# A change to a kernel

A Trainium2 kernel in raw Bass. Each change is traced through the code before it is run; then its result is given, and at the end why.

## The inputs

From the reference program:

~~~python
kernel_name = 'mk_perceiver_d2_seqx_r4_0c5ecc'
~~~

The reference program's inputs, by name, type and shape:

~~~text
x: float32 [16, 64, 256]
ctx_768: float32 [16, 1601, 192]
L0_xattn_wq: float32 [256, 256]
L0_xattn_bq: float32 [256]
L0_xattn_wk: float32 [192, 256]
L0_xattn_bk: float32 [256]
L0_xattn_wv: float32 [192, 256]
L0_xattn_bv: float32 [256]
L0_xattn_wo: float32 [256, 256]
L0_xattn_bo: float32 [256]
L0_attn_norm_w: float32 [256]
L0_attn_Wq: float32 [256, 1024]
L0_attn_Wkv: float32 [256, 1024]
L0_attn_Wout: float32 [512, 256]
L0_attn_q_gamma: float32 [16, 64]
L0_attn_k_gamma: float32 [8, 64]
L0_ffn_w1: float32 [256, 1024]
L0_ffn_b1: float32 [1024]
L0_ffn_w2: float32 [1024, 256]
L0_ffn_b2: float32 [256]
L1_xattn_Wq: float32 [256, 512]
L1_xattn_Wk: float32 [192, 512]
L1_xattn_Wv: float32 [192, 512]
L1_xattn_Wo: float32 [512, 256]
L1_xattn_bo: float32 [256]
L1_attn_t_k: float32 [256, 256]
L1_attn_t_v: float32 [256, 256]
L1_attn_t_q: float32 [256, 256]
L1_attn_W1: float32 [64, 256]
L1_attn_b1: float32 [64]
L1_attn_W2: float32 [256, 64]
L1_attn_b2: float32 [256]
L1_ffn_ln_gamma: float32 [256]
L1_ffn_ln_beta: float32 [256]
L1_ffn_router_w: float32 [8, 256]
L1_ffn_gate_up_w: float32 [8, 1536, 256]
L1_ffn_down_w: float32 [8, 256, 768]
L1_ffn_shared_gate_up_w: float32 [512, 256]
L1_ffn_shared_down_w: float32 [256, 256]
~~~

## The kernel

This version passes the check below. Parts that the changes do not touch are left out, as marked.

~~~python
from contextlib import ExitStack
import concourse.bass as bass
from concourse import mybir
F32 = mybir.dt.float32
F32R = mybir.dt.float32r
I32 = mybir.dt.int32
U32 = mybir.dt.uint32
ALU = mybir.AluOpType
ACT = mybir.ActivationFunctionType
AX = mybir.AxisListType
NB, NQ, D, DC, NK = 16, 64, 256, 192, 1601
NT = 8
# ... lines 13 to 18 left out
    def at(self, event=None, by=1):
        self.n += by
        if event is not None:
            self.value[event] = self.n
        return self.h
# ... lines 24 to 28 left out
    def then_inc(self, sem, by):
        return self
class Counting:
    def wait_ge(self, sem, value):
        return None
# ... lines 34 to 37 left out
    matmul = transpose = activation = copy = memset = tensor_copy = tensor_tensor = tensor_scalar = instruction
# ... lines 39 to 43 left out
    def wait_ge(self, sem, value):
        if value > 0 and self.met.get(id(sem), 0) < value:
            self.met[id(sem)] = value
            self.e.wait_ge(sem, value)
# ... lines 48 to 62 left out
def flat(v):
    return v.rearrange("p a b -> p (a b)")
# ... lines 65 to 69 left out
class Chip:
    def __init__(self, nc, d, out, ctx):
        self.nc, self.d, self.out, self.ctx, self.signals = nc, d, out, ctx, []
        self.ps = ctx.enter_context(nc.psum_tensor("ps", [128, 8, 512], F32))
# ... lines 74 to 96 left out
        self.dv, self.ac, self.po = self.sig("dve_own"), self.sig("act_own"), self.sig("pool_own")
# ... lines 98 to 113 left out
    def turn(self, e, out, v, k=128):
        return e.transpose(out, v, self.ident[0:k, 0:k])
# ... lines 116 to 145 left out
def turn_h_pe(c, e, w, tag, taken):
    n = 0
    for half in range(2):
        for k in range(2):
# ... lines 150 to 153 left out
            for i in range(4):
                m = c.turn(e, c.ps[:, n % 2, 128 * i:128 * i + 128], c.h[:, 4 * half + i, 128 * k:128 * k + 128])
            m.then_inc(c.hT_turned.at((tag, n)), 1)
            n += 1
def take_h_act(c, e, w, tag):
    for n in range(4):
        half, k = n // 2, n % 2
        w.wait_ge(*c.hT_turned((tag, n)))
        e.copy(c.hT[:, k, 512 * half:512 * half + 512], c.ps[:, n % 2, :]).then_inc(c.hT_act.at((tag, n)), 1)
def latents(c, first):
    nc, d, ps, hT = c.nc, c.d, c.ps, c.hT
    arena0, arenaR0 = first
    ar, arr = Carve(arena0), Carve(arenaR0)
# ... lines 167 to 182 left out
    N = 2 * NB
# ... lines 184 to 187 left out
    seen, m_made, m_turned, m_out = c.sig("seen"), c.sig("m_made"), c.sig("m_turned"), c.sig("m_out")
# ... lines 189 to 200 left out
    def has_val(s):
        return val(s)[0] < NB and val(s)[1] < 7
# ... lines 203 to 209 left out
    def at(*use):
        if use not in bank:
            bank[use] = len(bank) % 7
        return bank[use]
# ... lines 214 to 240 left out
    def splits(s):
        b, i = (s + 14) // 8, (s + 14) % 8
        return (b, i // 2) if i % 2 == 0 and 1 <= b < NB else None
    def sp(e, w):
# ... lines 245 to 262 left out
        w.wait_ge(*c.po("zeros"))
        e.dma_start(c.xs_d.rearrange("(i p) c -> p i c", p=128),
                    c.zeros[:, :].unsqueeze(1).broadcast_to([128, NS, D])).then_inc(c.zeroed.at("xs", 16), 16)
        for b in range(2, NB):
            load_raw(b)
    def pe(e, w):
# ... lines 269 to 305 left out
        def turn_h(i):
# ... lines 307 to 310 left out
            for j in range(4):
                a = c.turn(e, ps[:, bk, 128 * j:128 * j + 128], c.h[:, 4 * half + j, 128 * k:128 * k + 128])
# ... lines 313 to 323 left out
        def look_at(n, i):
# ... lines 325 to 327 left out
            for u in range(4):
                r, bk = slice(32 * u, 32 * u + 32), take("look", n, i, u)
                e.matmul(ps[:, bk, 0:real], flat(qd[n % 3])[r, :], K[n % 2][r, k.start:k.start + real],
                         start=True, stop=True).then_inc(seen.at((n, i)), 1)
                emptied[bk] = c.maxed((n, i, u))
        def turn_m(n):
            w.wait_ge(*m_made(n))
            bk = take("m", n)
            c.turn(e, ps[:, bk, 0:128], mR.bitcast(F32)).then_inc(m_turned.at(n), 1)
            emptied[bk] = m_out(n)
        def scores(n, s):
# ... lines 339 to 346 left out
            for t in range(T):
                k = slice(128 * (G0[s] + t), 128 * (G0[s] + t) + 128)
                for u in range(4):
                    r = slice(32 * u, 32 * u + 32)
                    a = e.matmul(ps[:, use[u], 128 * t:128 * t + 128], K[n % 2][r, k], flat(qd[n % 3])[r, :],
# ... lines 352 to 489 left out
    def act(e, w):
        def split(b, i):
# ... lines 492 to 497 left out
            e.copy(c1h[b % 2][:, k], raw1[b % 2][:, k]).then_inc(c.split_hi.at((x0, b, i, 1)), 1)
            e.copy(c2[b % 2][:, k], raw2[b % 2][:, k]).then_inc(c.split_hi.at((x0, b, i)), 1)
        def keys(n, i):
# ... lines 501 to 505 left out
            e.activation(K[n % 2][:, k.start:k.start + real], ps[:, at("k", n, i), 0:real], ACT.Identity,
                         bias=c.bkc[:, n % 2:n % 2 + 1]).then_inc(k_out.at((n, i)), 1)
        def vals(b, p):
# ... lines 509 to 512 left out
            e.copy(flat(V[b % 2][0:r, ts, :]), ps[0:r, at("v", b, p), 0:256 * nt]).then_inc(v_out.at((b, p)), 1)
        def turn_m(n):
# ... lines 515 to 517 left out
            e.copy(mT[n % 2], ps[:, at("m", n), 0:128]).then_inc(m_out.at(n), 1)
# ... lines 519 to 528 left out
        for k in ("wk", "wv"):
            w.wait_ge(*c.in_wkv("wv"))
            e.copy(wh[k], W[k]).then_inc(w_hi.at(k), 1)
# ... lines 532 to 537 left out
        for i in range(4):
            half, k = i // 2, i % 2
            w.wait_ge(*c.hT_turned((x0, i)))
            e.copy(hT[:, k, 512 * half:512 * half + 512], ps[:, at("h", i), :]).then_inc(c.hT_act.at((x0, i)), 1)
# ... lines 542 to 552 left out
    def pool(e, w):
        def split(b, i):
            k = slice(400 * i, 400 * i + 400 + (i == 3))
            w.wait_ge(*c.split_hi((x0, b, i, 1)))
            e.tensor_tensor(c1l[b % 2][:, k], raw1[b % 2][:, k], c1h[b % 2][:, k], ALU.subtract).then_inc(c.po.at(), 1)
            w.wait_ge(*c.split_hi((x0, b, i)))
            w.wait_ge(*c.po.now())
# ... lines 560 to 582 left out
        e.memset(c.zeros[:, :], 0.0).then_inc(c.po.at("zeros"), 1)
# ... lines 584 to 605 left out
    def ctx_done(w):
        w.wait_ge(*k_made((N - 1, 3)))
        w.wait_ge(*v_made((NB - 1, 6)))
    return pe, dve, act, pool, sp, ended, ctx_done
def selfattn(c, m, ended):
    d, ps, psf, hT = c.d, c.ps, c.psf, c.hT
# ... lines 612 to 614 left out
    ar, ah = Carve(m.sa), Carve(flat(c.h[:, :, :]))
# ... lines 616 to 622 left out
    at = Carve(m.sat)
# ... lines 624 to 639 left out
    def pe(e, w):
# ... lines 641 to 656 left out
        def turn_q(t):
# ... lines 658 to 660 left out
            for i in range(8):
                p = c.turn(e, psf[:, 128 * i:128 * i + 128], flat(qk[:, t, 2 * i:2 * i + 2, :]))
            p.then_inc(q_turn.at(t), 1)
            emptied[0] = emptied[1] = q_take(t)
        def turn_k(t):
            w.wait_ge(*k_unit(t))
            w.wait_ge(*emptied[2])
            for i in range(4):
                p = c.turn(e, ps[:, 2, 128 * i:128 * i + 128], flat(qk[:, t, 16 + 2 * i:18 + 2 * i, :]))
# ... lines 670 to 684 left out
        def output(t):
# ... lines 686 to 689 left out
            for u in range(2):
                w.wait_ge(*masked((t, u)))
                for i in range(4):
                    h = 2 * i + u
                    for b in range(2):
                        n = slice(64 * b, 64 * b + 64)
                        p = e.matmul(ps[:, 4 + 2 * b + h // 4, 128 * (h % 4):128 * (h % 4) + 65],
                                     flat(E[t % 2][n, 8 * u + 2 * i:8 * u + 2 * i + 2, :]), vx[n, t, h, :], start=True, stop=True)
# ... lines 698 to 701 left out
        def fold(t):
# ... lines 703 to 705 left out
            for b in range(2):
                for k in range(4):
                    p = e.matmul(ps[:, 3, 128 * k + 64 * b:128 * k + 64 * b + 64], flat(o1[:, 8 * b + 2 * k:8 * b + 2 * k + 2, :]),
# ... lines 709 to 813 left out
    def act(e, w):
        def split_w(i, j):
# ... lines 816 to 818 left out
            e.copy(hi[:, :, u], v[:, :, u]).then_inc(w_hi.at(2 * i + j), 1)
        def project(t):
# ... lines 821 to 826 left out
            e.copy(vx[:, t, :, 0:64], ps[:, bank(t, 3), :].rearrange("p (a c) -> p a c", c=64)).then_inc(v_out.at(t), 1)
# ... lines 828 to 831 left out
        def take_k(t):
# ... lines 833 to 835 left out
            e.copy(flat(kTs[t % 2]), ps[:, 2, :]).then_inc(k_take.at(t), 1)
        def scores(t):
# ... lines 838 to 840 left out
            for u in range(2):
                Eh = flat(E[t % 2][:, 8 * u:8 * u + 8, :])
# ... lines 843 to 845 left out
        def finish(t):
# ... lines 847 to 849 left out
            e.copy(flat(oT), ps[:, 3, :]).then_inc(c.a_out.at((sa, t)), 1)
# ... lines 851 to 855 left out
        for half in range(2):
            u = slice(512 * half, 512 * half + 512)
            w.wait_ge(*c.hT_dve((sa, 2 * half + 1)))
            e.copy(hTh[:, :, u], hT[:, :, u]).then_inc(h_hi.at(half), 1)
# ... lines 860 to 898 left out
def ffn(c, m, ended):
    d, ps = c.d, c.ps
# ... lines 901 to 953 left out
    def act(e, w):
        ended(w)
        w.wait_ge(*c.in_ff("f_w2"))
        e.copy(w1h, m.fw1).then_inc(w_hi.at("w1"), 1)
        e.copy(w2h, m.fw2).then_inc(w_hi.at("w2"), 1)
        norm_act(c, e, w, ff)
        for n in range(4):
            half, k = n // 2, n % 2
            w.wait_ge(*c.hT_turned((ff, n)))
            e.copy(hTh[:, k, 512 * half:512 * half + 512], ps[:, n % 2, :]).then_inc(c.hT_act.at((ff, n)), 1)
        for n in range(16):
# ... lines 965 to 968 left out
            e.activation(gs[n % 2], ps[:, 2 + n % 4, :], ACT.Gelu, bias=c.b1c[:, f:f + 1]).then_inc(gelu.at(n), 1)
            w.wait_ge(*gelu(n))
            e.copy(gTh[:, f, 512 * half:512 * half + 512], gs[n % 2]).then_inc(g_hi.at(n), 1)
# ... lines 972 to 986 left out
def xattn(c, m, ended):
    d, ps, hT, W = c.d, c.ps, c.hT, m.X1
# ... lines 989 to 992 left out
    aw, ar, arr = Carve(m.wsb), Carve(m.arena), Carve(m.arenaR)
# ... lines 994 to 1007 left out
    N = NP * NB
# ... lines 1009 to 1011 left out
    def raw1(b):
        return flat(c.h[:, :, :])[:, 0:NK] if b else P
# ... lines 1014 to 1021 left out
    def asks(n):
        b = n // NP + 1
        return b // 2 if n % NP == 0 and b < NB and b % 2 == 0 else None
    def sp(e, w):
# ... lines 1026 to 1047 left out
        for b in range(2, NB):
            load_raw(b)
            load_cn(b)
    def pe(e, w):
# ... lines 1052 to 1063 left out
        def absorb(b, g):
            qs = flat(qbd[b % 2][:, g * hpg:(g + 1) * hpg, :])
# ... lines 1066 to 1072 left out
        def turn_p(n, g):
# ... lines 1074 to 1077 left out
            for t in range(4 * g, min(4 * g + 4, KT)):
                k = 128 if t < 12 else KL
                p = c.turn(e, ps[0:k, bank, 128 * (t % 4):128 * (t % 4) + 128], P[:, 128 * t:128 * t + k])
# ... lines 1081 to 1114 left out
        def turn(n):
            w.wait_ge(*c.o_norm((x1, n)))
            w.wait_ge(*bank7[0])
            c.turn(e, ps[:, 7, 0:128], On[n % 2][:, 0:128])
            c.turn(e, ps[:, 7, 128:256], On[n % 2][:, 64:192]).then_inc(c.o_turned.at((x1, n)), 1)
            bank7[0] = o_take(n)
# ... lines 1121 to 1136 left out
        for n in range(N + 2):
# ... lines 1138 to 1154 left out
            if n >= 2:
                turn(n - 2)
# ... lines 1157 to 1162 left out
            if n < N and b + 1 < NB:
# ... lines 1164 to 1167 left out
    def dve(e, w):
# ... lines 1169 to 1182 left out
        def p_low(n, g):
            k, u = (128, 512) if g < 3 else (KL, 128)
            hi, lo = [flat(v[0:k, 4 * g:4 * g + u // 128, :]) for v in (PTh, PTl)]
# ... lines 1186 to 1202 left out
        def turn(n):
            b, j = n // NP, n % NP
            k = slice(64 * (b % 2), 64 * (b % 2) + 64)
            w.wait_ge(*c.o_turned((x1, n)))
            if b >= 2:
                w.wait_ge(*va_made((b // 2 - 1, j)))
            e.tensor_copy(oBA[:, j, :, k], ps[:, 7, 64:192].rearrange("p (a q) -> p a q", a=2)).then_inc(o_take.at(), 1)
            e.tensor_copy(oM[0:64, j, k], ps[0:64, 7, 0:64]).then_inc(o_take.at(), 1)
            e.tensor_copy(oM[64:128, j, k], ps[64:128, 7, 192:256]).then_inc(o_take.at(n), 1)
# ... lines 1212 to 1229 left out
        for n in range(N + 2):
# ... lines 1231 to 1249 left out
            if n >= 2:
                turn(n - 2)
            if n < N and b + 1 < NB:
# ... lines 1253 to 1257 left out
    def act(e, w):
        def split(b, i):
# ... lines 1260 to 1264 left out
            e.copy(c1h[a][:, k], raw1(b)[:, k]).then_inc(c.split_hi.at((x1, b, i, 1)), 1)
            e.copy(c2[a][:, k], raw2[:, k]).then_inc(c.split_hi.at((x1, b, i)), 1)
        def absorb(b, g):
# ... lines 1268 to 1271 left out
            e.copy(qh[:, :, k], ps[:, 7, 0:2 * NH].rearrange("p (a c) -> p a c", c=NH)).then_inc(qa_hi.at((b, g)), 1)
        def p_high(n, g):
# ... lines 1274 to 1277 left out
            e.copy(flat(PTh[0:k, 4 * g:4 * g + u // 128, :]), ps[0:k, 4 + g % 2, 0:u]).then_inc(c.p_hi.at((x1, n, g)), 1)
        def head_values(tile, g):
# ... lines 1280 to 1282 left out
            e.copy(aT[:, g, :], ps[:, 7, 0:128]).then_inc(c.a_out.at((x1, tile, g)), 1)
        ended(w)
        norm_act(c, e, w, x1)
        for i in range(4):
            split(0, i)
        take_h_act(c, e, w, x1)
        for g in range(G):
            absorb(0, g)
        for n in range(N + 2):
            b, j = n // NP, n % NP
            if 1 <= n <= N:
                p_high(n - 1, 0)
                p_high(n - 1, 1)
                p_high(n - 1, 2)
                p_high(n - 1, 3)
            if n < N:
                w.wait_ge(*c.maxed((x1, n)))
                if n:
                    w.wait_ge(*c.p_turned((x1, n - 1, 3)))
                else:
                    w.wait_ge(*c.split_lo((x1, 0, 3)))
                    w.wait_ge(*c.split_hi((x1, 0, 3)))
                e.activation(P[:, 0:1200].rearrange("p (a b) -> p a b", b=400), ps[:, 0:3, 0:400], ACT.Exp,
                             bias=mx[n % 2]).then_inc(c.exp_a.at((x1, n)), 1)
                e.activation(P[:, 1200:NK], ps[:, 3, 0:401], ACT.Exp, bias=mx[n % 2]).then_inc(c.exp_b.at((x1, n)), 1)
                if b + 1 < NB:
                    split(b + 1, j)
            if has_values(n):
                head_values(*has_values(n))
            if n < N and b + 1 < NB:
                absorb(b + 1, j)
    def pool(e, w):
        def split(b, i):
            a, k = b % 2, piece(i)
            w.wait_ge(*c.split_hi((x1, b, i, 1)))
            e.tensor_tensor(c1l[a][:, k], raw1(b)[:, k], c1h[a][:, k], ALU.subtract).then_inc(c.split_lo.at((x1, b, i)), 1)
        def blockdiag(b):
            i = b % 2
            v = qT[b // 2 % 2][:, :, 64 * i:64 * i + 64]
            w.wait_ge(*c.q_out((x1, b // 2)))
            if b >= 2:
                w.wait_ge(*absorbed((b - 2, G - 1)))
            w.wait_ge(*c.in_const("small"))
            for g in range(G):
                a = e.tensor_tensor(qbd[i][:, g * hpg:(g + 1) * hpg, :], v[:, g, :].unsqueeze(1).broadcast_to([128, hpg, 64]),
                                    c.mask1.unsqueeze(2).broadcast_to([128, hpg, 64]), ALU.mult)
                a.then_inc(c.q_diag.at((x1, b) if g == G - 1 else None), 1)
        def split_keys(b, i):
            o = cN[b % 2]
            w.wait_ge(*in_cn(b))
            if b >= 2:
                w.wait_ge(*c.summed((x1, (b - 1) * NP - 1)))
            t0, t1 = (0, 4, 7, 10)[i], (4, 7, 10, 12)[i]
            for k, t in [(128, slice(t0, t1))] + ([(KL, slice(12, 13))] if i == 3 else []):
                e.tensor_copy(o[0:k, t, 0:192], rawn[0:k, t, :]).then_inc(c.po.at(), 1)
                w.wait_ge(*c.po.now())
                a = e.tensor_tensor(o[0:k, t, 194:386], rawn[0:k, t, :], o[0:k, t, 0:192], ALU.subtract)
                a.then_inc(cn_made.at((b, i)), 1)
        ended(w)
        for i in range(4):
            split(0, i)
        blockdiag(0)
        w.wait_ge(*c.in_bias[2]("in"))
        w.wait_ge(*c.normed((x1, NT - 1)))
        e.tensor_tensor(c.x[:, :, :], c.x[:, :, :], c.biasb[:, :].unsqueeze(1).broadcast_to([128, NT, D]),
                        ALU.add).then_inc(c.biased.at(x1), 1)
        for n in range(N):
            b, j = n // NP, n % NP
            if j == 0 and b + 1 < NB:
                blockdiag(b + 1)
            if n == 0:
                for i in range(4):
                    split_keys(0, i)
            if b + 1 < NB:
                split(b + 1, j)
                split_keys(b + 1, j)
    def over(w):
        w.wait_ge(*c.projected((x1, NT - 1)))
        w.wait_ge(*c.dv(("moments", x1, NT - 1)))
        w.wait_ge(*c.a_out((x1, NT - 1, G - 1)))
        w.wait_ge(*cn_made((NB - 1, 3)))
    return pe, dve, act, pool, sp, over
def memory(c, m, ended):
# ... lines 1366 to 1380 stand in the diff
    b1s, tb2 = [c.tb1, ar(64, 1)], c.tb2
    tt = "tt"
    C = 0.001 * 2.0 / (NQ * D)
    C0 = 0.3989422804014327
    in_t, in_p, diff = c.sig("in_t"), c.sig("in_p"), c.sig("diff")
    made, taken_act, taken_dve = c.sig("t_made"), c.sig("t_act"), c.sig("t_dve")
    gram_made, gram_out = c.sig("gram_made"), c.sig("gram_out")
    pre, acted, slope = c.sig("pre"), c.sig("acted"), c.sig("slope")
    u_act, u_pool, parts = c.sig("u_act"), c.sig("u_pool"), c.sig("parts")
    turned_h, h_taken = c.sig("turned_h"), c.sig("h_taken")
    rec, res_t, res_turned, res = c.sig("rec"), c.sig("res_t"), c.sig("res_turned"), c.sig("res")
    gb1 = c.sig("gb1")
    dhid, dact, gW2, gW1, gW2T = c.sig("dhid"), c.sig("dact"), c.sig("gW2"), c.sig("gW1"), c.sig("gW2T")
    updated, e_biased, q_biased = c.sig("updated"), c.sig("e_biased"), c.sig("q_biased")
    ans = c.sig("ans")
    turned = c.sig("t_turned")
    def taken(n):
        return taken_act(n) if n % 2 else taken_dve(n)
    def inputs_done(w):
        w.wait_ge(*taken(19))
        w.wait_ge(*taken(18))
    def cols(t):
        return slice(64 * t, 64 * t + 64)
    def both(t):
        return slice(0 if t < NB else 1, 2 if t else 1)
    def span(t):
        return slice(64 * both(t).start, 64 * both(t).stop)
    def U(t):
        return ps[0:64, t % 2, :]
    def sp(e, w):
# ... lines 1411 to 1417 stand in the diff
        for i in range(8):
            e.dma_start(m.gu[:, 3072 * i:3072 * i + 3072], d["m_gu"][i].rearrange("p a b -> p (a b)")).then_inc(m.in_gu.at(i, 16), 16)
    def pe(e, w):
        ended(w)
        turn_h_pe(c, e, w, tt, c.hT_act)
        n = 0
        for V in (tk, tq, wd):
            for k2 in range(2):
                for half in range(2):
                    w.wait_ge(*c.hT_act((tt, 3)))
                    w.wait_ge(*in_t("t_q"))
                    w.wait_ge(*diff("in"))
                    if n >= 4:
                        w.wait_ge(*taken(n - 4))
                    mm(e, ps[:, n % 4, :], [(V[:, k, 128 * k2:128 * k2 + 128], hT[:, k, 512 * half:512 * half + 512])
                                            for k in range(2)]).then_inc(made.at(n), 1)
                    n += 1
        for b in range(0, NB, 2):
            w.wait_ge(*taken(n - 4))
            w.wait_ge(*taken(2))
            w.wait_ge(*taken(3))
            for i in range(2):
                for k in range(2):
                    p = c.turn(e, ps[0:64, n % 4, 256 * i + 128 * k:256 * i + 128 * k + 128], zq[k][:, 0, cols(b + i)])
            p.then_inc(made.at(n), 1)
            n += 1
        w.wait_ge(*taken(6))
        w.wait_ge(*taken(7))
        for j in range(4):
            for i in range(4):
                t, s = 4 * j + i + 1, both(4 * j + i + 1)
                for k in range(2):
                    p = e.matmul(ps[0:64, 4 + j, 128 * i + 64 * s.start:128 * i + 128].rearrange("p (a b) -> p a b", b=64),
                                 zq[k][:, 0, cols(t - 1)], zq[k][:, s, cols(t)], start=(k == 0), stop=(k == 1))
            p.then_inc(gram_made.at(j), 1)
        def first(t):
            if t >= 2:
                w.wait_ge(*u_act(("out", t - 2)))
                w.wait_ge(*updated(("W1", t - 2)))
            o = U(t)[:, span(t)].rearrange("p (a b) -> p a b", b=64)
            for k in range(2):
                p = e.matmul(o, W1T[:, k, :], zq[k][:, both(t), cols(t)], start=(k == 0), stop=(t == 0 and k == 1))
            if t == 0:
                p.then_inc(pre.at(0), 1)
        def correct(t):
            w.wait_ge(*dact(t - 1))
            a = span(t).start
            e.matmul(U(t)[:, a:128], da, gram[:, t - 1, a:128], start=False, stop=True).then_inc(pre.at(t), 1)
            if t < NB:
                w.wait_ge(*h_taken(t - 1))
                e.matmul(ps[0:64, 2, 128:129], da, minus, start=True, stop=True).then_inc(gb1.at(t), 1)
        def grad_W2T(t):
            w.wait_ge(*res(t))
            w.wait_ge(*h_taken(t))
            if t:
                w.wait_ge(*updated(("W2T", t - 1)))
            e.matmul(ps[0:64, 6, 0:256], hs[t % 2][:, 64:128], dr, start=True, stop=True).then_inc(gW2T.at(t), 1)
        def grad_W1(t):
            for k in range(2):
                p = e.matmul(ps[:, 4, 64 + 64 * k:128 + 64 * k], z[:, t, 128 * k:128 * k + 128], da, start=True, stop=True)
            p.then_inc(gW1.at(t), 1)
        def second(t):
            w.wait_ge(*acted(t))
            if t:
                w.wait_ge(*updated(("W2T", t - 1)))
                w.wait_ge(*res_t(t - 1))
            if t >= 2:
                w.wait_ge(*ans(t - 2))
            for k in range(2):
                p = e.matmul(ps[:, 3, 128 * k + span(t).start:128 * k + span(t).stop], W2T[:, 128 * k:128 * k + 128], hg[:, span(t)],
                             start=True, stop=True)
            p.then_inc(rec.at(t), 1)
        def grad_W2(t):
            if t:
                w.wait_ge(*updated(("W2", t - 1)))
            for k in range(2):
                p = e.matmul(ps[:, 7, 64 * k:64 * k + 64], dr[:, 128 * k:128 * k + 128], hs[t % 2][:, 64:128], start=True, stop=True)
            p.then_inc(gW2.at(t), 1)
        def turn_hidden(t):
            w.wait_ge(*slope(t))
            if t:
# ... lines 1499 to 1505 stand in the diff
                w.wait_ge(*updated(("W2", t - 1)))
                w.wait_ge(*updated(("W1", t - 1)))
            mm(e, ps[0:64, 4, 0:64], [(drT[:, k, :], W2[:, k, :]) for k in range(2)]).then_inc(dhid.at(t), 1)
        def turn_res(t):
            if t:
                w.wait_ge(*res(t - 1))
            for k in range(2):
                p = c.turn(e, ps[0:64, 5, 128 * k:128 * k + 128], drT[:, k, :])
            p.then_inc(res_turned.at(t), 1)
        inputs_done(w)
        w.wait_ge(*c.in_const("small"))
# ... lines 1517 to 1522 stand in the diff
                correct(t)
                grad_W2T(t - 1)
                if t < NB:
                    grad_W2(t - 1)
            second(t)
            if t < NB:
                if t:
                    grad_W1(t - 1)
                turn_hidden(t)
                back(t)
                turn_res(t)
                first(t + 1)
        w.wait_ge(*ans(NB - 1))
        for t in range(NT):
            if t >= 2:
                w.wait_ge(*c.x_new((tt, t - 2)))
            for k in range(2):
                p = c.turn(e, ps[:, t % 2, 128 * k:128 * k + 128], zq[k][:, 1, 64 + 128 * t:192 + 128 * t])
            p.then_inc(turned.at(t), 1)
    def places(n):
        if n < 8:
            o = 64 * (n // 4) + 512 * (n % 2)
# ... lines 1545 to 1551 stand in the diff
        def bias_1(t):
            w.wait_ge(*gb1(t))
            w.wait_ge(*u_act(("out", t - 1)))
            if t >= 2:
                w.wait_ge(*updated(("b1", t - 1)))
            e.tensor_tensor(b1s[t % 2], b1s[1 - t % 2], ps[0:64, 2, 128:129], ALU.add).then_inc(updated.at(("b1", t)), 1)
# ... lines 1558 to 1564 stand in the diff
            w.wait_ge(*u_pool(("safe", t)))
            e.tensor_tensor(rc, us, de, ALU.mult).then_inc(c.dv.at(), 1)
            w.wait_ge(*u_pool(("bell", t)))
            e.scalar_tensor_tensor(ph, th, 1.0, uu, ALU.add, ALU.mult).then_inc(c.dv.at(), 1)
            w.wait_ge(c.dv.h, c.dv.n - 1)
            e.reciprocal(rc, rc).then_inc(c.dv.at(), 1)
            w.wait_ge(*u_pool(("part", t)))
            w.wait_ge(c.dv.h, c.dv.n - 1)
            e.scalar_tensor_tensor(ph, ph, C0, nd, ALU.mult, ALU.add).then_inc(c.dv.at(), 1)
            w.wait_ge(*c.dv.now())
            e.tensor_tensor(sl, ph, rc, ALU.mult).then_inc(slope.at(t), 1)
        def answer(t):
            w.wait_ge(*rec(t + 1))
            w.wait_ge(*q_biased(t))
            for k in range(2):
                p = e.tensor_tensor(zq[k][:, 1, cols(t + 1)], ps[:, 3, 128 * k + 64:128 * k + 128], qb_[t % 2][:, k, :], ALU.add)
                p.then_inc(ans.at(t if k else None), 1)
        ended(w)
# ... lines 1583 to 1589 stand in the diff
            e.tensor_copy(dst, src).then_inc(taken_dve.at(n), 1)
# ... lines 1591 to 1605 stand in the diff
                update(flat(W2), ps[:, 7, 0:128], "W2", t - 1)
            w.wait_ge(*rec(t))
            w.wait_ge(*e_biased(t))
            if t:
                w.wait_ge(*res_turned(t - 1))
            e.tensor_tensor(drT, ps[:, 3, 0:256].rearrange("p (a c) -> p a c", c=128)[:, :, 0:64], eb, ALU.add).then_inc(res_t.at(t), 1)
            if t:
                w.wait_ge(*gW1(t - 1))
                update(flat(W1T), ps[:, 4, 64:192], "W1", t - 1)
# ... lines 1615 to 1621 stand in the diff
            if t:
# ... lines 1623 to 1629 stand in the diff
            w.wait_ge(*turned(t))
            e.tensor_tensor(c.x[:, t, :], ps[:, t % 2, 0:256], c.x[:, t, :], ALU.add).then_inc(c.x_new.at((tt, t)), 1)
            w.wait_ge(*c.x_new((tt, t)))
            moments(c, e, w, tt, t)
    def act(e, w):
        ended(w)
        norm_act(c, e, w, tt)
        take_h_act(c, e, w, tt)
        for n in range(1, 20, 2):
            dst, src = places(n)
            w.wait_ge(*made(n))
            e.copy(dst, src).then_inc(taken_act.at(n), 1)
        w.wait_ge(*c.in_const("small"))
        for t in range(NB + 1):
            b1 = b1s[(t - 1) % 2] if t else b1s[0]
# ... lines 1645 to 1651 stand in the diff
                w.wait_ge(*u_act(("sq", t)))
                e.activation(th, sq, ACT.Tanh, scale=-0.25).then_inc(u_act.at(("tanh", t)), 1)
# ... lines 1654 to 1666 stand in the diff
        for t in range(NB):
            w.wait_ge(*u_act(("sq", t)))
            e.tensor_scalar(m1, sq, 1e-24, 2e-12, ALU.is_lt, ALU.mult).then_inc(u_pool.at(("tiny", t)), 1)
            w.wait_ge(*u_act(("out", t)))
            w.wait_ge(*u_pool(("tiny", t)))
            e.tensor_tensor(us, u, m1, ALU.add).then_inc(u_pool.at(("safe", t)), 1)
            w.wait_ge(*u_pool(("safe", t)))
            e.tensor_tensor(uu, u, us, ALU.mult).then_inc(u_pool.at(("bell", t)), 1)
            w.wait_ge(*parts(t))
            e.tensor_tensor(nd, nu, de, ALU.mult).then_inc(u_pool.at(("part", t)), 1)
            w.wait_ge(*updated(("b2", t)))
            if t + 1 < NB:
                bias_e(t + 1)
            if t >= 2:
                w.wait_ge(*ans(t - 2))
            for k in range(2):
                p = e.tensor_tensor(qb_[t % 2][:, k, :], zq[k][:, 1, cols(t + 1)], tb2[:, k:k + 1].broadcast_to([128, 64]), ALU.add)
                p.then_inc(q_biased.at(t if k else None), 1)
    def over(w):
        w.wait_ge(*turned(NT - 1))
        w.wait_ge(*c.dv(("moments", tt, NT - 1)))
        w.wait_ge(*acted(NB))
        w.wait_ge(*q_biased(NB - 1))
    return pe, dve, act, pool, sp, over
def moe(c, m, ended):
    d, ps, hT, x = c.d, c.ps, c.hT, c.x
    gu, dn, sgu, sdn, rw = m.gu, m.dn, m.sgu, m.sdn, m.rw
    ar = Carve(m.rest)
    xs = [ar(128, 256) for _ in range(3)]
    XT = [ar(128, 2, 128) for _ in range(2)]
    ar2 = Carve(m.rest, ar.off)
    sT, sgs = ar2(128, 2, 512), [ar2(128, 512) for _ in range(2)]
    a_, aT = [ar(128, 768) for _ in range(2)], [ar(128, 6, 128) for _ in range(2)]
    sg = [ar(128, 256) for _ in range(3)]
    yS = [ar(128, 256) for _ in range(2)]
    lg, pr, oh1, oh2, tmp, M, base, slot = [ar(128, NT, 8) for _ in range(8)]
    cnt, nt, start, end = [ar(128, 8) for _ in range(4)]
    pos = ar(128, 16)
    v1, v2, f_, g1, g2 = [ar(128, NT) for _ in range(5)]
    texp = ar(128, NS)
    cmp_ = ar(128, 512)
    ipos, itu, itd = m.irest[:, 0:16], m.irest[0:1, 16:16 + NS], m.irest[0:1, 40:40 + NS]
    mcc = Carve(m.mc)
    tri, ones, lt, k128, iota = mcc(128, 128), mcc(128, 128), mcc(128, 8, 8), mcc(128, 8), mcc(128, NS)
    yg = [gu[:, 256 * i:256 * i + 256] for i in range(16)]
    mo = "mo"
    in_dn, scattered = c.sig("in_dn"), c.sig("scattered")
    in_xs, out_ys, in_yg = [c.sig(f"in_xs{i}") for i in range(3)], [c.sig(f"out_ys{i}") for i in range(2)], [c.sig(f"in_yg{i}") for i in range(NT)]
    routed, routing, prob = c.sig("routed"), c.sig("routing"), c.sig("prob")
    sh_up, sh_silu, sh_act, sh_down = c.sig("sh_up"), c.sig("sh_silu"), c.sig("sh_act"), c.sig("sh_down")
    b_turned, b_taken, g_made, silu = c.sig("b_turned"), c.sig("b_taken"), c.sig("g_made"), c.sig("silu")
    a_made, a_turned, a_taken, y_made, y_out = c.sig("a_made"), c.sig("a_turned"), c.sig("a_taken"), c.sig("y_made"), c.sig("y_out")
    def b3(v):
        return v.unsqueeze(2).broadcast_to([128, NT, 8])
    def store(e, t0, t1):
        e.dma_start(c.out.rearrange("(t b) n c -> (b n) t c", b=2)[:, t0:t1, :], x[:, t0:t1, :]).then_inc(m.stored.at(t1, 16), 16)
    def sp(e, w):
        def load_block(i):
            w.wait_ge(*scattered(15))
            if i >= 3:
                w.wait_ge(*b_turned(i - 3))
            e.dma_start(xs[i % 3], c.xs_d[128 * i:128 * i + 128, :]).then_inc(in_xs[i % 3].at(i, 16), 16)
        def store_y(i):
            w.wait_ge(*y_out(i))
            e.dma_start(c.ys_d[128 * i:128 * i + 128, :], yS[i % 2]).then_inc(out_ys[i % 2].at(i, 16), 16)
        ended(w)
        for i in range(8):
            e.dma_start(dn[:, 1536 * i:1536 * i + 1536], d["m_dn"][i].rearrange("p a b -> p (a b)")).then_inc(in_dn.at(i, 16), 16)
        for i in range(3):
            load_block(i)
        for i in range(NS):
            if i + 3 < NS:
                load_block(i + 3)
            if i:
                store_y(i - 1)
        store_y(NS - 1)
        w.wait_ge(*c.x_new((mo, 4)))
        store(e, 0, 5)
        w.wait_ge(*c.x_new((mo, 6)))
        store(e, 5, 7)
# ... lines 1747 to 1749 left out
    def pe(e, w):
# ... lines 1751 to 1767 left out
        def turn_block(i):
            w.wait_ge(*in_xs[i % 3](i))
            w.wait_ge(*emptied[6])
            for k in range(2):
                p = c.turn(e, ps[:, 6, 128 * k:128 * k + 128], xs[i % 3][:, 128 * k:128 * k + 128])
# ... lines 1773 to 1787 left out
        def turn_a(i):
            for n, b in ((4, 3), (2, 4)):
# ... lines 1790 to 1792 left out
                for f in range(n):
                    p = c.turn(e, ps[:, b, 128 * f:128 * f + 128], a_[i % 2][:, 128 * (f0 + f):128 * (f0 + f) + 128])
# ... lines 1795 to 1819 left out
        e.matmul(ps[:, 7, 0:64], tri, flat(M), start=True, stop=True)
        e.matmul(ps[:, 7, 64:128], ones, flat(M), start=True, stop=True).then_inc(routed.at("ranks"), 1)
# ... lines 1822 to 1974 left out
    def act(e, w):
# ... lines 1976 to 1987 left out
        def turn_a(i):
            for n, b in ((4, 3), (2, 4)):
# ... lines 1990 to 1993 left out
                e.copy(flat(aT[i % 2][:, f0:f0 + n, :]), ps[:, b, 0:128 * n]).then_inc(a_taken.at((i, b)), 1)
# ... lines 1995 to 2029 left out
def program(nc, d, out):
    ctx = ExitStack()
    with ctx:
# ... lines 2033 to 2060 left out
        m.rest = c.sb("rest", [128, 6800])
# ... lines 2062 to 2097 left out
        def sync(e, w):
            x0_sp(e, w)
            ctx_done(w)
            for dst, k in ((m.aWq, "a_wq"), (m.aWkv, "a_wkv"), (m.aWout, "a_wout")):
                e.dma_start(dst, d[k]).then_inc(c.in_sa.at(k, 16), 16)
            x0_over(w)
            for dst, k in ((m.fw1, "f_w1"), (m.fw2, "f_w2")):
                e.dma_start(dst, d[k]).then_inc(c.in_ff.at(k, 16), 16)
# ... lines 2106 to 2110 left out
        for engine in (tensor, vector, scalar, gpsimd, sync):
# ... lines 2112 to 2130 left out
def layout(np, i):
    a = {k: np.asarray(v) for k, v in i.items()}
    C = np.ascontiguousarray
# ... lines 2134 to 2136 left out
    r["ctxT"] = C(a["ctx_768"].transpose(0, 2, 1))
# ... lines 2138 to 2146 left out
    def col(v, n):
        return C(v.reshape(n, 128).T)
    def rows(w, n):
        return C(w.reshape(n, 128, w.shape[1]).transpose(1, 0, 2))
# ... lines 2151 to 2158 left out
    r["tb1"] = C(a["L1_attn_b1"].reshape(64, 1))
# ... lines 2160 to 2167 left out
    for k in ("wk", "wv"):
        r["x0_" + k] = C(twice(a["L0_xattn_" + k].T).reshape(256, 2, 128).transpose(2, 1, 0))
# ... lines 2170 to 2181 left out
    r["x1_wv"] = C(np.stack([second[:128], first[64:], np.concatenate([first[:64], second[128:]], 0)], 2))
    r["x1_wo"] = rows(a["L1_xattn_Wo"], 4)
    for k in "kvq":
        r["t_" + k] = rows(C(a["L1_attn_t_" + k].T), 2)
    r["t_W1T"] = rows(C(a["L1_attn_W1"].T), 2)
    r["t_W2T"] = C(a["L1_attn_W2"].T)
    r["t_W2"] = rows(a["L1_attn_W2"], 2)
    r["m_rw"] = rows(C(a["L1_ffn_router_w"].T), 2)
    g = a["L1_ffn_gate_up_w"].transpose(0, 2, 1).reshape(8, 2, 128, 2, 3, 256)
    r["m_gu"] = C(g.transpose(0, 2, 1, 4, 3, 5).reshape(8, 128, 2, 1536))
# ... lines 2192 to 2194 left out
    r["mc"] = C(np.concatenate(rows_, 1).astype(f))
    r["m_dn"] = C(a["L1_ffn_down_w"].transpose(0, 2, 1).reshape(8, 6, 128, 256).transpose(0, 2, 1, 3))
    r["m_sgu"] = rows(C(a["L1_ffn_shared_gate_up_w"].T), 2)
    r["m_sdn"] = rows(C(a["L1_ffn_shared_down_w"].T), 2)
    r["tb1"] = np.concatenate([r["tb1"]] * 2, 0)
    names = ("par", "parq", "mask1", "fold", "bq", "bkc", "bvc", "eord", "normw", "qg", "kg", "b1c", "tb1", "tb2", "lng", "lnb")
    r["small"] = C(np.concatenate([r.pop(n) for n in names], 1))
# ... lines 2202 to 2213 left out
~~~

## The check

Each version is built for the chip and then run in the instruction-level simulator with its race detector on. The run must end, and the outputs must be finite and agree with the reference within bounds. A version can fail by a data race, a semaphore race, a deadlock, NaN or inf, wrong values, a read of memory that it has not written, or a refusal by the build. The simulator fills memory that was never written with NaN and refuses most reads of bytes that still belong to an earlier tile. The race detector takes semaphore waits and drains, with what follows from them, as order. Queue order serves between TensorE's matmuls and transposes, except in the row-tile case below; on another engine it does not order a compute instruction's write after an earlier compute instruction's read, whatever the distance. It also counts as data races, when nothing orders them, two engines on one PSUM bank and 32-partition quadrant, reads included; two matmuls from different row tiles of one tiling mode into one bank and quadrant; and two Pool instructions in which different Q7 cores both read or both write the same 16 partitions, the cores being counted from each operand's start partition. A wait on an engine's compute instruction covers its earlier compute instructions. Most reads of SBUF or PSUM bytes last written under another tensor's name are refused, padding included.

## Change 1, to the kernel above

~~~diff
--- before.py
+++ after.py
@@ -1366,15 +1366,15 @@
     d, ps, hT = c.d, c.ps, c.hT
     ar = Carve(m.third)
     tk, tv, tq = ar(128, 2, 256), ar(128, 2, 256), ar(128, 2, 256)
-    W1T, W2T, W2 = ar(128, 2, 64), ar(64, 256), ar(128, 2, 64)
+    W1T, W2T, W2 = ar(128, 2, 64), ar(128, 256), ar(128, 2, 64)
     zq = [ar(128, 2, 1088) for _ in range(2)]
     eT = ar(128, 2, 1024)
-    z = ar(64, NB, 256)
+    z = ar(128, NB, 256)
     wd = ar(128, 2, 256)
-    gram, minus = ar(64, NB, 128), ar(64, 1)
-    hg, sl, da, dr = ar(64, 128), ar(64, 64), ar(64, 64), ar(64, 256)
+    gram, minus = ar(128, NB, 128), ar(128, 1)
+    hg, sl, da, dr = ar(128, 128), ar(64, 64), ar(128, 64), ar(128, 256)
     u, sq, th, m1, us, uu, nu, nd, de, ph, rc = [ar(64, 64) for _ in range(11)]
-    hs = [ar(64, 128) for _ in range(2)]
+    hs = [ar(128, 128) for _ in range(2)]
     drT, eb = ar(128, 2, 64), ar(128, 2, 64)
     qb_ = [ar(128, 2, 64) for _ in range(2)]
     gb2 = ar(128, 2)
@@ -1411,7 +1411,7 @@
         ended(w)
         for dst, k in ((tk, "t_k"), (tv, "t_v"), (tq, "t_q")):
             e.dma_start(dst, d[k]).then_inc(in_t.at(k, 16), 16)
-        for dst, k in ((W1T, "t_W1T"), (W2T, "t_W2T"), (W2, "t_W2")):
+        for dst, k in ((W1T, "t_W1T"), (W2T[0:64], "t_W2T"), (W2, "t_W2")):
             e.dma_start(dst, d[k]).then_inc(in_p.at(k, 16), 16)
         for dst, k in ((m.sgu, "m_sgu"), (m.sdn, "m_sdn"), (m.rw, "m_rw"), (m.mc, "mc")):
             e.dma_start(dst, d[k]).then_inc(m.in_shared.at(k, 16), 16)
@@ -1499,7 +1499,7 @@
                 w.wait_ge(*h_taken(t - 1))
                 w.wait_ge(*updated(("b1", t)))
             c.turn(e, ps[0:64, 2, 0:64], sl, 64)
-            c.turn(e, ps[0:64, 2, 64:128], hg[:, 0:64], 64).then_inc(turned_h.at(t), 1)
+            c.turn(e, ps[0:64, 2, 64:128], hg[0:64, 0:64], 64).then_inc(turned_h.at(t), 1)
         def back(t):
             w.wait_ge(*res_t(t))
             if t:
@@ -1517,6 +1517,7 @@
         w.wait_ge(*in_p("t_W2"))
         w.wait_ge(*gram_out(3))
         w.wait_ge(*c.dv("gram pad"))
+        w.wait_ge(*c.po("rest"))
         first(0)
         for t in range(NB + 1):
             if t:
@@ -1545,7 +1546,7 @@
             return zq[n // 2 % 2][:, n // 4, o:o + 512], ps[:, n % 4, :]
         if n < 12:
             return eT[:, n // 2 % 2, 512 * (n % 2):512 * (n % 2) + 512], ps[:, n % 4, :]
-        return flat(z[:, 2 * (n - 12):2 * (n - 12) + 2, :]), ps[0:64, n % 4, :]
+        return flat(z[0:64, 2 * (n - 12):2 * (n - 12) + 2, :]), ps[0:64, n % 4, :]
     def dve(e, w):
         def update(dst, src, what, t):
             e.scalar_tensor_tensor(dst, src, -C, dst, ALU.mult, ALU.add).then_inc(updated.at((what, t)), 1)
@@ -1558,7 +1559,7 @@
         def slope_of(t):
             w.wait_ge(*u_pool(("tiny", t)))
             w.wait_ge(*acted(t))
-            e.scalar_tensor_tensor(nu, m1, 0.5, hg[:, 0:64], ALU.mult, ALU.add).then_inc(c.dv.at(), 1)
+            e.scalar_tensor_tensor(nu, m1, 0.5, hg[0:64, 0:64], ALU.mult, ALU.add).then_inc(c.dv.at(), 1)
             w.wait_ge(*u_act(("tanh", t)))
             e.tensor_scalar(de, th, -1.0, 1.0, ALU.mult, ALU.add).then_inc(parts.at(t), 1)
             w.wait_ge(*parts(t))
@@ -1583,7 +1584,7 @@
         norm_dve(c, e, w, tt)
         w.wait_ge(*in_t("t_q"))
         e.tensor_tensor(wd, tk, tv, ALU.subtract).then_inc(diff.at("in"), 1)
-        e.memset(minus, -C).then_inc(c.dv.at("gram pad"), 1)
+        e.memset(minus[0:64], -C).then_inc(c.dv.at("gram pad"), 1)
         for n in range(0, 20, 2):
             dst, src = places(n)
             w.wait_ge(*made(n))
@@ -1591,15 +1592,15 @@
         for j in range(4):
             w.wait_ge(*gram_made(j))
             n = 4 if j < 3 else 3
-            e.tensor_scalar(gram[:, 4 * j:4 * j + n, 0:128], ps[0:64, 4 + j, 0:128 * n].rearrange("p (a b) -> p a b", b=128),
+            e.tensor_scalar(gram[0:64, 4 * j:4 * j + n, 0:128], ps[0:64, 4 + j, 0:128 * n].rearrange("p (a b) -> p a b", b=128),
                             1.0, -C, ALU.add, ALU.mult).then_inc(gram_out.at(None if j == 3 else j), 1)
-        e.tensor_scalar(gram[:, NB - 1, 64:128], ps[0:64, 7, 448:512], 1.0, -C, ALU.add, ALU.mult).then_inc(gram_out.at(3), 1)
+        e.tensor_scalar(gram[0:64, NB - 1, 64:128], ps[0:64, 7, 448:512], 1.0, -C, ALU.add, ALU.mult).then_inc(gram_out.at(3), 1)
         w.wait_ge(*in_p("t_W2"))
         for t in range(NB):
             if t:
                 bias_1(t)
                 w.wait_ge(*gW2T(t - 1))
-                update(W2T, ps[0:64, 6, 0:256], "W2T", t - 1)
+                update(W2T[0:64], ps[0:64, 6, 0:256], "W2T", t - 1)
             slope_of(t)
             if t:
                 w.wait_ge(*gW2(t - 1))
@@ -1615,7 +1616,7 @@
                 answer(t - 1)
             w.wait_ge(*h_taken(t))
             w.wait_ge(*dhid(t))
-            e.tensor_tensor(da, ps[0:64, 4, 0:64], hs[t % 2][:, 0:64], ALU.mult).then_inc(dact.at(t), 1)
+            e.tensor_tensor(da[0:64], ps[0:64, 4, 0:64], hs[t % 2][0:64, 0:64], ALU.mult).then_inc(dact.at(t), 1)
             w.wait_ge(*res_t(t))
             e.tensor_reduce(gb2, drT, AX.X, ALU.add).then_inc(c.dv.at(), 1)
             w.wait_ge(*c.dv.now())
@@ -1623,7 +1624,7 @@
                 w.wait_ge(*q_biased(t - 1))
             update(tb2, gb2, "b2", t)
         w.wait_ge(*gW2T(NB - 1))
-        update(W2T, ps[0:64, 6, 0:256], "W2T", NB - 1)
+        update(W2T[0:64], ps[0:64, 6, 0:256], "W2T", NB - 1)
         answer(NB - 1)
         w.wait_ge(*ans(NB - 1))
         for t in range(NT):
@@ -1645,7 +1646,7 @@
             w.wait_ge(*pre(t))
             if t >= 2:
                 w.wait_ge(*updated(("b1", t - 1)))
-            e.activation(hg[:, span(t)], U(t)[:, span(t)], ACT.Gelu, bias=b1).then_inc(acted.at(t), 1)
+            e.activation(hg[0:64, span(t)], U(t)[:, span(t)], ACT.Gelu, bias=b1).then_inc(acted.at(t), 1)
             if t < NB:
                 e.activation(sq, U(t)[:, 0:64], ACT.Square, bias=b1).then_inc(u_act.at(("sq", t)), 1)
                 e.activation(u, U(t)[:, 0:64], ACT.Identity, bias=b1).then_inc(u_act.at(("out", t)), 1)
@@ -1654,13 +1655,16 @@
                 w.wait_ge(*turned_h(t))
                 if t >= 2:
                     w.wait_ge(*gW2(t - 2))
-                e.copy(hs[t % 2], ps[0:64, 2, 0:128]).then_inc(h_taken.at(t), 1)
+                e.copy(hs[t % 2][0:64], ps[0:64, 2, 0:128]).then_inc(h_taken.at(t), 1)
                 w.wait_ge(*res_turned(t))
-                e.copy(dr, ps[0:64, 5, 0:256]).then_inc(res.at(t), 1)
+                e.copy(dr[0:64], ps[0:64, 5, 0:256]).then_inc(res.at(t), 1)
     def pool(e, w):
         def bias_e(t):
             e.tensor_tensor(eb, eT[:, :, cols(t)], tb2.unsqueeze(2).broadcast_to([128, 2, 64]), ALU.add).then_inc(e_biased.at(t), 1)
         ended(w)
+        for v in (flat(z[64:128]), flat(gram[64:128]), minus[64:128], W2T[64:128], hg[64:128], da[64:128], dr[64:128], hs[0][64:128], hs[1][64:128]):
+            e.memset(v, 0.0).then_inc(c.po.at("rest"), 1)
+        w.wait_ge(*c.po("rest"))
         inputs_done(w)
         w.wait_ge(*c.in_const("small"))
         bias_e(0)
~~~

### Trace

1. Diff in order.
 - Carve: `W2T`, `z`, `gram`, `minus`, `hg`, `da`, `dr`, `hs` go from 64 to 128 partitions; free sizes unchanged.
 - `sp`: the `t_W2T` load goes to `W2T[0:64]`.
 - `turn_hidden`: reads `hg[0:64, 0:64]`.
 - `pe`: new wait `c.po("rest")` before `first(0)`.
 - `places`, `slope_of`, the `minus` memset, the gram evacuations, the `W2T` updates, the `da` product, Gelu, and the `hs` and `dr` copies: each cut to partitions 0..63.
 - `pool`: nine memsets of partitions 64..127, event "rest" of `pool_own`, then a wait.
 - Not edited, but altered through the shapes: the matmuls in `correct`, `grad_W2T`, `grad_W1`, `second`, `grad_W2`. Their contraction becomes 128.

2. Space. Does the carve outgrow `m.third`? The free sizes stay the same: `z` 4096 columns, `gram` 2048, `W2T` 256, `dr` 256, `hg` and each `hs` 128, `da` 64, `minus` 1. The body of `Carve` is left out; in `ar(64, 64)` the first argument is the partition count, and SBUF is partition by free bytes. On that reading the growth is zero columns.

3. Shapes of each matmul, with contraction on dim 0.
 - `correct`: `da` [128,64] against `gram[:, t - 1, a:128]` [128,128] (t=1..15, a=0) or [128,64] (t=16, a=64). Output is `U(t)[:, a:128]`, 64 partitions.
 - gb1: `da` against `minus` [128,1], output `ps[0:64, 2, 128:129]`.
 - `grad_W2T`: `hs[t % 2][:, 64:128]` [128,64] against `dr` [128,256], output [64,256].
 - `grad_W1`: `z[:, t, 128k..]` [128,128] against `da`, output [128,64].
 - `second`: `W2T[:, 128k..]` [128,128] against `hg[:, span(t)]`, 64 columns at t=0, 128 at t=1..15, 64 at t=16.
 - `grad_W2`: `dr[:, 128k..]` against `hs[..][:, 64:128]`, output [128,64].

 In every pair both operands have 128 partitions starting at 0. No pair was left half widened. `turn_hidden` keeps k=64 with `sl` and `hg[0:64, 0:64]`, matching `ident[0:64, 0:64]`.

4. Who writes the upper halves? The memset list is `z`, `gram`, `minus`, `W2T`, `hg`, `da`, `dr`, `hs[0]`, `hs[1]`: nine entries, against eight widened names with `hs` counted twice. None is missing, and each covers the whole free extent. Upper products are therefore 0 times 0, which adds nothing to the sums over rows 0..63. The values agree with the 64-row version.

5. Lower halves before first read. At j=3, n=3, so the loop fills `gram` 12..14 and the extra instruction fills 15 at columns 64:128. The last read is t=16 with a=64, on columns 64:128 of entry 15; columns 0:64 of entry 15 below partition 64 are never read. `z[0:64]` gets n=12..19, two entries each, 16 in all. At t=0 Gelu writes `hg[0:64, 0:64]`, and `second(0)` reads only those columns; the upper rows were set by Pool.

6. Is every upper read after the memsets? PE waits on `c.po("rest")` before `first(0)`. `at("rest")` overwrites `value[event]` nine times, so the event holds the ninth count. PE is written before Pool, as it is with `c.dv("gram pad")`, and a `Counting` stand-in is present for a counting run; its details are left out. Earlier PE work in this phase (`tk`, `tq`, `wd`, `zq`, `hT`) touches no widened buffer. Does any other engine read an upper half? The DVE and ACT reads of these names are `hg[0:64, 0:64]`, `hs[t % 2][0:64, 0:64]` and `update(W2T[0:64], ...)`; none does. Closed by the PE wait.

7. Could another write by an unrelated engine race the memsets? The DMA to `W2T[0:64]`, the ACT writes into `hg`, `hs`, `dr`, and the DVE writes to `da`, `gram`, `minus` all stay at partitions 0..63. The memsets stay at 64..127 and are disjoint. Older users of those bytes are in the phases before; the memsets follow `ended(w)`, and xattn's `over` waits `projected` on PE, the moments on DVE, `a_out` on ACT and `cn_made((NB - 1, 3))` on Pool, each the tail of its engine there. The `tk` loads into the same tensor rely on that wait too.

8. Pool cores. A memset at start partition 64 puts partitions 64..79 on core 0 as the check counts, while a 128-partition operand puts them on core 4. The nine memsets all start at 64, so they agree with one another. Before them, `split_keys(15, 3)` wrote from partition 0, but `ended(w)` waits for `cn_made((NB - 1, 3))`, the last of those. After them, `bias_e(0)` starts at 0 on 128 partitions; the Trainium skill's GPSIMD page says successive Pool instructions are no barrier between cores. The line `w.wait_ge(*c.po("rest"))` stands between and supplies the order.

9. Semaphore side. The nine increments come from one engine, and the waits ask for the final count, which no subset of them reaches. Could xattn's Pool increments of the same semaphore confuse it? They are earlier on the same queue and are already inside the cumulative count. Whether "rest" is also an event name on `c.po` elsewhere is in left-out lines; the printed ones show only "zeros".

10. Deadlock. The Pool memsets need only `ended`. PE's new wait needs only Pool. Pool's next wait, `inputs_done`, needs PE's twenty products, which PE issues before its new wait. There is no cycle.

11. PSUM and row tiles. Does the wider contraction mix row tiles in one bank? `first` already contracted 128 rows into `U(t)`, and `correct` now does the same. In bank 4, `back` and `grad_W1` both use 128 rows. In bank 2 the 64-row transposes of `turn_hidden(t)` meet the 128-row gb1 matmul. For t=5, `turn_hidden(5)` waits `updated(("b1", 5))`, which follows gb1(5); the gb1 of `correct(6)` waits `h_taken(5)`, which follows `turned_h(5)`. Both directions have a semaphore path, and output positions and start flags are unchanged.

12. Operand rules. Pool writes SBUF only. `flat(z[64:128])` and `flat(gram[64:128])` step one row in dim 0 and run contiguously in the free dim. Start partition 64 is a quadrant start. DVE pairs such as `m1` with `hg[0:64, 0:64]` start in the same quadrant, and Gelu's bias is still paired with a 64-partition operand.

13. End of phase. Does the next phase overwrite these bytes while a memset is pending? `over` waits `q_biased(NB - 1)`, far later on Pool, and Pool itself waited for the memsets.

14. Weighing. The riskiest access is the 128-row read of `da`, `dr`, `hs`, `hg`, `W2T`, `gram`, `z` and `minus` by PE; it is closed by PE's `w.wait_ge(*c.po("rest"))` and the complete memset list. The Pool core change is closed by Pool's own wait. What remains unseen is `Carve` and the reuse of the event name. The forecast is a pass.

Verdict before the run: it passes the check (chance of passing: 90 in 100).

### Result

The version passed the check. It also gave the right result on a Trainium2 chip.

## Why change 1 passed

A near version failed with a data race:

~~~text
RaceCondition: Serialization hazard (Pool instruction with Q7 core 0 writing SBUF partitions 64-79 then Pool instruction with Q7 core 4 writing SBUF partitions 64-79): the earlier instruction is Pool instruction #619 and engine Pool is only synchronized with Pool instructions through #610 when the current instruction issues; two Q7 cores both reading, or both writing, the same 16 SBUF partitions at the same time can corrupt data and hang the Pool engine (seen on trn2 hardware). Make the Pool engine wait for the earlier instruction's completion before it issues the current one.
Earlier instruction:
[cut]
~~~

From that version to this one:

~~~diff
--- before.py
+++ after.py
@@ -1665,4 +1665,5 @@
         for v in (flat(z[64:128]), flat(gram[64:128]), minus[64:128], W2T[64:128], hg[64:128], da[64:128], dr[64:128], hs[0][64:128], hs[1][64:128]):
             e.memset(v, 0.0).then_inc(c.po.at("rest"), 1)
+        w.wait_ge(*c.po("rest"))
         inputs_done(w)
         w.wait_ge(*c.in_const("small"))
~~~

The place most likely to break is on Pool. The nine added `e.memset(v, 0.0)` all start at partition 64, while `bias_e(0)` after them writes `eb`, a 128-partition operand starting at 0. Because the Q7 cores are counted from each operand's start, partitions 64-79 belong to core 0 in a memset and to core 4 in `bias_e(0)`.

The rule comes from the message: Pool must wait for the earlier instruction's completion before another core writes the same 16 partitions. The GPSIMD page agrees that consecutive Pool instructions are no barrier.

`inputs_done(w)` cannot supply that order, since `taken(18)` and `taken(19)` do not depend on the memsets. The line that does is Pool's own `w.wait_ge(*c.po("rest"))`, which asks for the ninth memset's count.

The near version differs only by lacking that line. Its message has core 0 writing 64-79 as #619, with Pool synchronized only through #610. That gap of nine fits the nine memsets, so #619 is likely the one on `hs[1][64:128]` and the later instruction likely `bias_e(0)`; the message as printed names neither.

The widened matmuls need a different wait: PE's `w.wait_ge(*c.po("rest"))` before `first(0)`, which puts the zeros in place before any 128-row read.

The trace in hindsight. The forecast was right. Step 8 decided it: it found core 0 against core 4 on partitions 64..79 and closed it with Pool's own wait, exactly the line the near version lacks. Step 6 closed the other real risk, the PE reads of the upper halves.

One step is false. Step 10 says "PE's twenty products": the twenty `made` groups are twelve matmul groups (three operands by two `k2` by two halves) and eight transpose groups, and `inputs_done` also needs the DVE and ACT copies that set `taken`. These do not wait on the memsets, so its finding of no cycle stands.

Steps 2, 6, 9 and 12 leaned on left-out lines: the body of `Carve`, the counting run, other uses of the "rest" event, and the shape of `c.tb1`. The pass shows no failure from them in this version.

To carry over. When Pool instructions starting at partition 64 are added ahead of Pool work starting at partition 0 on an overlapping range, check that Pool itself waits for their completion; a wait on PE for the same event does not order Pool's own cores.
